# Re-timing of the Pool queue's row gathers and row returns in the first expert pass

A Trainium2 kernel in raw Bass, reviewed for correctness before it was run.

## The reference

~~~python
import numpy as np
import jax
import jax.numpy as jnp
def _softmax(x, axis=-1):
    return jax.nn.softmax(x, axis=axis)
def _gelu(x):
    return jax.nn.gelu(x, approximate=True)
def _silu(x):
    return jax.nn.silu(x)
def _sigmoid(x):
    return jax.nn.sigmoid(x)
def _layernorm(x, axis=-1, eps=1e-05):
    m = jnp.mean(x, axis=axis, keepdims=True)
    v = jnp.var(x, axis=axis, keepdims=True)
    return (x - m) / jnp.sqrt(v + eps)
def _scatter_add(tgt, idx, src, axis=0):
    return tgt.at[idx].add(src)
def _segment_sum(src, seg, n):
    return jax.ops.segment_sum(src, seg, n)
kernel_name = 'mk_macaron_d1_jaxref_r8_b66e17'
def setup_inputs(seed: int=0):
    np.random.seed(seed)
    _w = jnp.asarray
    def _L0_attn_setup():
        import jax, jax.numpy as jnp
        import numpy as np
        D_MODEL, N_HEADS, D_FF = (128, 16, 512)
        SCALE = 0.1
        NUM_BITS = 8
        LEVELS = 1 << NUM_BITS
        HALF = LEVELS // 2
        MAX_EXP = 4
        EPS = 1e-05
        def pow2_weight(key, shape, max_exp=MAX_EXP):
            k1, k2 = jax.random.split(key)
            sign = jax.random.randint(k1, shape, -1, 2).astype(jnp.float32)
            e = jax.random.randint(k2, shape, max_exp, max_exp + 4).astype(jnp.float32)
            return sign * jnp.exp2(-e)
        def _layernorm(x, g, b):
            mu = jnp.mean(x, axis=-1, keepdims=True)
            var = jnp.var(x, axis=-1, keepdims=True)
            return (x - mu) * jax.lax.rsqrt(var + EPS) * g + b
        def _lookup_act(x):
            grid = (jnp.arange(LEVELS, dtype=jnp.float32) - HALF) * SCALE
            table = jax.nn.gelu(grid)
            idx = jnp.clip(jnp.round(x / SCALE).astype(jnp.int32) + HALF, 0, LEVELS - 1)
            return table[idx]
        def _linear_attention(x, wq, wk, wv, wo):
            B, S, D = x.shape
            H, Dh = (N_HEADS, D // N_HEADS)
            q = (x @ wq).reshape(B, S, H, Dh)
            k = (x @ wk).reshape(B, S, H, Dh)
            v = (x @ wv).reshape(B, S, H, Dh)
            phi_q = jax.nn.elu(q) + 1.0
            phi_k = jax.nn.elu(k) + 1.0
            kv = jnp.einsum('bshd,bshe->bhde', phi_k, v)
            z = jnp.sum(phi_k, axis=1)
            num = jnp.einsum('bshd,bhde->bshe', phi_q, kv)
            den = jnp.einsum('bshd,bhd->bsh', phi_q, z)[..., None] + 1e-06
            out = (num / den).reshape(B, S, D)
            return out @ wo
        key = jax.random.key(seed)
        ks = jax.random.split(key, 8)
        x = jax.random.normal(ks[0], (4, 256, D_MODEL), dtype=jnp.float32)
        return {'x': x, 'ln1_g': jnp.ones((D_MODEL,), jnp.float32), 'ln1_b': jnp.zeros((D_MODEL,), jnp.float32), 'wq': pow2_weight(ks[1], (D_MODEL, D_MODEL)), 'wk': pow2_weight(ks[2], (D_MODEL, D_MODEL)), 'wv': pow2_weight(ks[3], (D_MODEL, D_MODEL)), 'wo': pow2_weight(ks[4], (D_MODEL, D_MODEL)), 'ln2_g': jnp.ones((D_MODEL,), jnp.float32), 'ln2_b': jnp.zeros((D_MODEL,), jnp.float32), 'w1': pow2_weight(ks[5], (D_MODEL, D_FF)), 'w2': pow2_weight(ks[6], (D_FF, D_MODEL))}
    _L0_attn_in = _L0_attn_setup()
    def _L0_ffn_setup():
        import jax, jax.numpy as jnp
        import numpy as np
        D_MODEL = 128
        D_FF = 512
        N_EXPERTS = 8
        INIT_SCALE = 0.1
        def _trunc_normal(key, shape, std):
            return std * jax.random.truncated_normal(key, -2.0, 2.0, shape, dtype=jnp.float32)
        key = jax.random.key(seed)
        ks = jax.random.split(key, 5)
        x = jax.random.normal(ks[0], (4, 128, D_MODEL), dtype=jnp.float32)
        router_W = _trunc_normal(ks[1], (D_MODEL, N_EXPERTS), INIT_SCALE / np.sqrt(D_MODEL))
        router_b = jnp.zeros((N_EXPERTS,), dtype=jnp.float32)
        W1 = _trunc_normal(ks[2], (N_EXPERTS, D_MODEL, D_FF), INIT_SCALE / np.sqrt(D_MODEL))
        b1 = jnp.zeros((N_EXPERTS, D_FF), dtype=jnp.float32)
        W2 = _trunc_normal(ks[3], (N_EXPERTS, D_FF, D_MODEL), INIT_SCALE / np.sqrt(D_FF))
        b2 = jnp.zeros((N_EXPERTS, D_MODEL), dtype=jnp.float32)
        return {'x': x, 'router_W': router_W, 'router_b': router_b, 'W1': W1, 'b1': b1, 'W2': W2, 'b2': b2}
    _L0_ffn_in = _L0_ffn_setup()
    _d = {'L0_attn_x': _L0_attn_in['x'], 'L0_attn_ln1_g': _L0_attn_in['ln1_g'], 'L0_attn_ln1_b': _L0_attn_in['ln1_b'], 'L0_attn_wq': _L0_attn_in['wq'], 'L0_attn_wk': _L0_attn_in['wk'], 'L0_attn_wv': _L0_attn_in['wv'], 'L0_attn_wo': _L0_attn_in['wo'], 'L0_attn_ln2_g': _L0_attn_in['ln2_g'], 'L0_attn_ln2_b': _L0_attn_in['ln2_b'], 'L0_attn_w1': _L0_attn_in['w1'], 'L0_attn_w2': _L0_attn_in['w2'], 'L0_ffn_router_W': _L0_ffn_in['router_W'], 'L0_ffn_router_b': _L0_ffn_in['router_b'], 'L0_ffn_W1': _L0_ffn_in['W1'], 'L0_ffn_b1': _L0_ffn_in['b1'], 'L0_ffn_W2': _L0_ffn_in['W2'], 'L0_ffn_b2': _L0_ffn_in['b2']}
    _x0 = _d['L0_attn_x']
    _d['L0_attn_x'] = jax.random.normal(jax.random.fold_in(jax.random.key(seed), 1), (4, 512, 128), dtype=_x0.dtype)
    del _x0
    return _d
def reference(L0_attn_x, L0_attn_ln1_g, L0_attn_ln1_b, L0_attn_wq, L0_attn_wk, L0_attn_wv, L0_attn_wo, L0_attn_ln2_g, L0_attn_ln2_b, L0_attn_w1, L0_attn_w2, L0_ffn_router_W, L0_ffn_router_b, L0_ffn_W1, L0_ffn_b1, L0_ffn_W2, L0_ffn_b2):
    def _L0_attn_ref(x, ln1_g, ln1_b, wq, wk, wv, wo, ln2_g, ln2_b, w1, w2):
        import jax, jax.numpy as jnp
        import numpy as np
        D_MODEL, N_HEADS, D_FF = (128, 16, 512)
        SCALE = 0.1
        NUM_BITS = 8
        LEVELS = 1 << NUM_BITS
        HALF = LEVELS // 2
        MAX_EXP = 4
        EPS = 1e-05
        def pow2_weight(key, shape, max_exp=MAX_EXP):
            k1, k2 = jax.random.split(key)
            sign = jax.random.randint(k1, shape, -1, 2).astype(jnp.float32)
            e = jax.random.randint(k2, shape, max_exp, max_exp + 4).astype(jnp.float32)
            return sign * jnp.exp2(-e)
        def _layernorm(x, g, b):
            mu = jnp.mean(x, axis=-1, keepdims=True)
            var = jnp.var(x, axis=-1, keepdims=True)
            return (x - mu) * jax.lax.rsqrt(var + EPS) * g + b
        def _lookup_act(x):
            grid = (jnp.arange(LEVELS, dtype=jnp.float32) - HALF) * SCALE
            table = jax.nn.gelu(grid)
            idx = jnp.clip(jnp.round(x / SCALE).astype(jnp.int32) + HALF, 0, LEVELS - 1)
            return table[idx]
        def _linear_attention(x, wq, wk, wv, wo):
            B, S, D = x.shape
            H, Dh = (N_HEADS, D // N_HEADS)
            q = (x @ wq).reshape(B, S, H, Dh)
            k = (x @ wk).reshape(B, S, H, Dh)
            v = (x @ wv).reshape(B, S, H, Dh)
            phi_q = jax.nn.elu(q) + 1.0
            phi_k = jax.nn.elu(k) + 1.0
            kv = jnp.einsum('bshd,bshe->bhde', phi_k, v)
            z = jnp.sum(phi_k, axis=1)
            num = jnp.einsum('bshd,bhde->bshe', phi_q, kv)
            den = jnp.einsum('bshd,bhd->bsh', phi_q, z)[..., None] + 1e-06
            out = (num / den).reshape(B, S, D)
            return out @ wo
        x = x + _linear_attention(_layernorm(x, ln1_g, ln1_b), wq, wk, wv, wo)
        h = _layernorm(x, ln2_g, ln2_b)
        x = x + _lookup_act(h @ w1) @ w2
        return x
    def _L0_ffn_ref(x, router_W, router_b, W1, b1, W2, b2):
        import jax, jax.numpy as jnp
        import numpy as np
        D_MODEL = 128
        D_FF = 512
        N_EXPERTS = 8
        INIT_SCALE = 0.1
        def _trunc_normal(key, shape, std):
            return std * jax.random.truncated_normal(key, -2.0, 2.0, shape, dtype=jnp.float32)
        logits = jnp.einsum('bsd,de->bse', x.astype(jnp.float32), router_W) + router_b
        probs = jax.nn.softmax(logits, axis=-1)
        top1 = jnp.argmax(probs, axis=-1)
        mask = jax.nn.one_hot(top1, N_EXPERTS, dtype=x.dtype)
        gates = mask * probs.astype(x.dtype)
        h = jax.nn.relu(jnp.einsum('bsd,edf->besf', x, W1) + b1[:, None, :])
        y = jnp.einsum('besf,efd->besd', h, W2) + b2[:, None, :]
        out = jnp.einsum('bse,besd->bsd', gates, y)
        return out
    x = L0_attn_x
    x = x + 0.5 * _L0_ffn_ref(_layernorm(x, axis=-1), L0_ffn_router_W, L0_ffn_router_b, L0_ffn_W1, L0_ffn_b1, L0_ffn_W2, L0_ffn_b2)
    x = x + _L0_attn_ref(_layernorm(x, axis=-1), L0_attn_ln1_g, L0_attn_ln1_b, L0_attn_wq, L0_attn_wk, L0_attn_wv, L0_attn_wo, L0_attn_ln2_g, L0_attn_ln2_b, L0_attn_w1, L0_attn_w2)
    x = x + 0.5 * _L0_ffn_ref(_layernorm(x, axis=-1), L0_ffn_router_W, L0_ffn_router_b, L0_ffn_W1, L0_ffn_b1, L0_ffn_W2, L0_ffn_b2)
    return x
_drawn_inputs = setup_inputs
def setup_inputs(seed=0):
    import zlib
    import numpy as np
    out = dict(_drawn_inputs(seed))
    spreads = {'L0_attn_ln1_g': (1.0, 0.6),
     'L0_attn_ln1_b': (0.0, 0.8),
     'L0_attn_ln2_g': (1.0, 0.6),
     'L0_attn_ln2_b': (0.0, 2.0),
     'L0_ffn_router_b': (0.0, 0.719),
     'L0_ffn_b1': (0.0, 0.8),
     'L0_ffn_b2': (0.0, 0.708)}
    factors = {'L0_attn_wq': 8.0,
     'L0_attn_wk': 8.0,
     'L0_attn_wv': 8.0,
     'L0_attn_wo': 8.0,
     'L0_ffn_router_W': 6.52,
     'L0_ffn_W1': 8.0,
     'L0_ffn_W2': 8.0}
    for name, (base, spread) in spreads.items():
        noise = np.random.default_rng([zlib.crc32(name.encode()), seed]).standard_normal(out[name].shape)
        drawn = base * np.exp(spread * noise) if base else spread * noise
        out[name] = jnp.asarray(drawn.astype(out[name].dtype))
    for name, factor in factors.items():
        out[name] = (out[name] * factor).astype(out[name].dtype)
    return out
~~~

## The kernel before

This version passed the check below.

Parts that the change does not touch are left out, as marked.

~~~python
import numpy as np
import concourse.bass as bass
from concourse import mybir
from contextlib import ExitStack
P = 128
D = 128
B = 4
S = 512
TOK = B * S
T = TOK // P
GT = S // P
NG = T // GT
NE = 8
F = 512
FC = F // P
H = 16
DH = D // H
LEVELS = 256
HALF = LEVELS // 2
NT = (TOK + NE * (P - 1)) // P
NV = NG * NE
TPE = TOK // P
TPE_BITS = TPE.bit_length() - 1
UPTO = [(S * (g + 1) + NE * (P - 1)) // P for g in range(NG)]
BACK = {17: (0, 1), 18: (2, 3), 20: (4, 5), 21: (6, 7)}
PICKED = 2 * GT
PARTS = 2
NV1 = PARTS * NE
SURE = (TOK - S - NE * (P - 1) + P - 1) // P
CODES = NE * TPE + 1
ALIGNED = 32
MEAN_AT, RSTD_AT, TOK_AT, LG_AT = D, D + 1, D + 2, D + 4
PW = LG_AT + NE
FILL = CODES * P * PW // P
UNROLL = 8
RING = 4
FIRST = 3
LEAD = 4
AHEAD = UNROLL + 2
UNPACED, STEP, PACED_BACK = 5, 1.53, 2
FILL_AT, FILL_PARTS = 10, 4
ROWS_BY_ACT = 4
ROWS_BY_POOL = 3
POOL_ROWS = 2
W2_BY_ACT = 3
H1_BY_POOL = 2
WARM_START, WARM_FRONT, WARM_ROUTE, WARM_GATHER, WARM_STEP, WARM_TAIL = 14, 6, 16, 14, 6, 10
EPS = 1e-5
MAGIC = 1.5 * 2.0 ** 23
W1_AT, B1_AT, B2_AT, W2_AT, EW = 0, F, F + FC, F + FC + D, F + FC + D + FC * D
CW = W2_AT
def bc(ap, shape):
    return ap.broadcast_to(list(shape))
def macaron_kernel(nc, x_d, g1_d, b1_d, wq_d, wk_d, wv_d, wo_d, g2_d, b2_d, w1_d, w2_d,
                   rw_d, rb_d, ew1_d, eb1_d, ew2_d, eb2_d, out_d):
    f32, bf16, f16 = mybir.dt.float32, mybir.dt.bfloat16, mybir.dt.float16
    i16, i32, u32 = mybir.dt.int16, mybir.dt.int32, mybir.dt.uint32
    ALU, ACT, AX = mybir.AluOpType, mybir.ActivationFunctionType, mybir.AxisListType.X
    x_v = x_d.rearrange("b (p j) d -> p b j d", j=GT)
    xn_scr = nc.dram_tensor("xn_scratch", [TOK, D], f32, kind="Internal").ap()
    xn_scr_v = xn_scr.rearrange("(b p j) d -> p b j d", b=NG, j=GT)
    slot_scr = nc.dram_tensor("slot_scratch", [NT * P, D], f32, kind="Internal").ap()
    slot_scr_v = slot_scr.rearrange("(k p) d -> p k d", p=P)
    row_scr = nc.dram_tensor("row_scratch", [CODES * P, PW], f32, kind="Internal").ap()
    row_scr_v = row_scr.rearrange("(c p) w -> c p w", p=P)
    row_fill_v = row_scr.rearrange("(p r) w -> p (r w)", p=P)
    out_rows = out_d.rearrange("b s d -> (b s) d")
    ctx = ExitStack()
    with ctx:
        def sb(name, shape, dt=f32):
            return ctx.enter_context(nc.sbuf_tensor(name, shape, dt))
        def sem(name):
            return ctx.enter_context(nc.semaphore(name))
        x = sb("x", [P, T, D])
        xi = sb("xi", [P, T, D])
        xn = sb("xn", [P, T, D])
        stat = sb("stat", [P, GT, 6])
        mv = sb("mv", [P, T, 2])
        vin = sb("vin", [P, 2, GT, 2])
        rstd = sb("rstd", [P, T, 2])
        nmean = sb("nmean", [P, 2, GT, 1])
        avar = sb("avar", [P, T, 2])
        alog = sb("alog", [P, T, 2])
        aguess = sb("aguess", [P, T, 2])
        astep = sb("astep", [P, GT, 2])
        shift = sb("shift", [P, T, 2])
        wq = sb("wq", [D, D])
        wkv = sb("wkv", [D, 2 * D])
        wo = sb("wo", [D, D])
        w1 = sb("w1", [D, F])
        w2 = sb("w2", [P, FC, D])
        rw = sb("rw", [D, NE])
        rwc = sb("rwc", [D, NE])
        avg = sb("avg", [P, P])
        rb = sb("rb", [P, NE])
        gb = sb("gb", [D, 4])
        eb1r = sb("eb1r", [NE * FC, P])
        ew = sb("ew", [P, NE, EW])
        ident = sb("ident", [P, P])
        ones_bf = sb("ones_bf", [P, P], bf16)
        before = sb("before", [P, P], bf16)
        bmask = sb("bmask", [P, H, DH])
        hmask = sb("hmask", [P, H])
        prefer = sb("prefer", [P, NE])
        rowid = sb("rowid", [P, P], f16)
        tileid = sb("tileid", [P, NT])
        token1 = sb("token1", [P, T])
        mhalf = sb("mhalf", [P, GT, 2])
        sel_end = sb("sel_end", [NV, NG, NE])
        sel_gap = sb("sel_gap", [NV, NG, NE])
        sel_step = sb("sel_step", [NV, NG, NE])
        add_step = sb("add_step", [NV, 2])
        whole = sb("whole", [1, NV])
        whole1 = sb("whole1", [1, NV1])
        ecapb = sb("ecapb", [P, GT, NE], bf16)
        ones_v = sb("ones_v", [NV, P])
        xnT = sb("xnT", [D, T, P])
        lg = sb("lg", [P, T, NE])
        lmax = sb("lmax", [P, T])
        ex = sb("ex", [P, T, NE])
        key = sb("key", [P, T, NE])
        kmax = sb("kmax", [P, T])
        oh = sb("oh", [P, T, NE], bf16)
        psum_e = sb("psum_e", [P, T])
        gate = sb("gate", [P, T])
        eid = sb("eid", [P, NT], i32)
        codei = sb("codei", [P, NT], i32)
        v3 = sb("v3", [P, T, NE])
        pos = sb("pos", [P, T])
        qf = sb("qf", [P, T])
        rf = sb("rf", [P, T])
        inq = sb("inq", [P, T, NT], f16)
        hits = sb("hits", [P, 1])
        sums = sb("sums", [P, NG, NE])
        tcol = sb("tcol", [NV, 1])
        inv = sb("inv", [NV, NT])
        kq = sb("kq", [P, T, NT])
        ktok = sb("ktok", [P, T])
        posu = sb("posu", [P, T], u32)
        inr = sb("inr", [P, T, P], f16)
        off_row = sb("off_row", [P, ROWS_BY_ACT, P], f16)
        minus_token1 = sb("minus_token1", [P, T])
        srcu = sb("srcu", [P, NT], u32)
        Xg = sb("Xg", [P, UNROLL, D])
        ewc_own = sb("ewc_own", [P, UNROLL, CW])
# ... lines 146 to 176 left out
        bank = [ctx.enter_context(nc.psum_tensor(f"bank{i}", [P, 512], f32)) for i in range(8)]
# ... lines 178 to 213 left out
        code_ps = sem("code_ps")
        posu_ready = sem("posu_ready")
        inr_ready = sem("inr_ready")
        rf_ready = sem("rf_ready")
# ... lines 218 to 223 left out
        ewc_in = [sem(f"ewc_in{u}") for u in range(UNROLL)]
        xg_T = sem("xg_T")
        xT_ready = sem("xT_ready")
        h_ps = sem("h_ps")
        last_ps = sem("last_ps")
        hT_ready = sem("hT_ready")
# ... lines 230 to 287 left out
        PICKS = [[(0, 2), (2, 2)], [(g, 1) for g in range(NG)]]
        def picks(m, g=NG - 1):
            return m * len(PICKS[0]) + 1 + [first + n > g for first, n in PICKS[m]].index(True)
        LN = [(kind, b) for kind in ("m0", "l", "m1") for b in range(B)]
        LN_AT = {k: i + 1 for i, k in enumerate(LN)}
# ... lines 293 to 311 left out
        def tiles_of(g):
            return UPTO[g] - (UPTO[g - 1] if g else 0)
        def load_w2(eng, experts):
            for e in experts:
                eng.dma_start(ew[:, e, W2_AT:EW].rearrange("p (c d) -> p c d", d=D),
                              ew2_d[e, :, :].rearrange("(c p) d -> p c d", p=P)).then_inc(w2_in, 16)
        def up_bank(k, c):
            return bank[6] if k + 1 == NT and c >= FC // 2 else bank[2 + k % 2]
        def xn_bank(m, g):
            return 0 if m else g % 2
        def hidden_bank(c):
            return bank[(2, 3, 4, 1)[c]]
        def row_bank(b, j):
            return bank[(7, 6, 1, 3)[j]] if b + 1 == B else bank[6 + b % 2]
        def logits_bank(m, g):
            return 5 if m or g < 2 else 6
        block = ctx.enter_context(nc.Block(no_gpsimd_drain=True))
        @block.sync
        def _(sp):
# ... lines 331 to 349 left out
            for k in range(NT):
# ... lines 351 to 353 left out
                if k >= FIRST:
                    sp.wait_ge(xg_T, max(1, k - LEAD))
                if k >= UNROLL:
                    sp.wait_ge(y_ready, 1 + k - UNROLL)
# ... lines 358 to 376 left out
            for k in range(FIRST, NT):
# ... lines 378 to 383 left out
                if k >= UNROLL:
                    sp.wait_ge(out_done[t.ahead], 16 * t.round)
                    load_rows(sp, t, codes[k])
                    sp.wait_ge(o_ready, 1 + k - UNROLL)
                sp.wait_ge(xg_T, NT + max(1, k - LEAD))
                load_weights(t, expert_of(codes[k]))
            for u in range(UNROLL):
                sp.wait_ge(out_done[u], 16 * uses(u))
        @block.gpsimd
        def _(pool):
            chain = [0]
            def link(ins):
                chain[0] += 1
                ins.then_inc(pool_chain, 1)
                pool.wait_ge(pool_chain, chain[0])
            g = nc.gpsimd
            g.memset(ident[:, :], 0.0).then_inc(pool_chain, 1)
            g.memset(ones_bf[:, :], 1.0).then_inc(pool_chain, 1)
            g.memset(bmask[:, :, :], 1.0).then_inc(pool_chain, 1)
            g.memset(hmask[:, :], 1.0).then_inc(pool_chain, 1)
            g.memset(before[:, :], 1.0).then_inc(pool_chain, 1)
            g.memset(avg[:, :], 1.0 / D).then_inc(pool_chain, 1)
            g.memset(sel_end[:, :, :], 1.0).then_inc(pool_chain, 1)
            g.memset(sel_gap[:, :, :], 1.0).then_inc(pool_chain, 1)
            g.memset(sel_step[:, :, :], 0.0).then_inc(pool_chain, 1)
            g.memset(add_step[:, 0:1], 0.0).then_inc(pool_chain, 1)
            g.memset(add_step[:, 1:2], float(TPE)).then_inc(pool_chain, 1)
            g.memset(ones_v[:, :], 1.0).then_inc(pool_chain, 1)
            g.memset(whole[:, :], (P - 1.0) / P - 0.498046875).then_inc(pool_chain, 1)
            g.memset(whole1[:, NE:NV1], -0.498046875).then_inc(pool_chain, 1)
            g.memset(whole1[:, 0:NE], (P - 1.0) / P - 0.498046875).then_inc(pool_chain, 1)
            chain[0] += 15
            g.memset(mhalf[:, :, :], -0.5).then_inc(const_ready, 1)
            pool.wait_ge(pool_chain, chain[0])
            g.affine_select(out=ident[:, :], in_=ident[:, :], compare_op=ALU.not_equal, fill=1.0, base=0,
                            pattern=[[-1, P]], channel_multiplier=1).then_inc(const_ready, 1)
            g.iota(prefer[:, :], [[-1, NE]], base=NE, channel_multiplier=0,
                   allow_small_or_imprecise_dtypes=True).then_inc(const_ready, 1)
            g.affine_select(out=before[:, :], in_=before[:, :], compare_op=ALU.is_gt, fill=0.0, base=0,
                            pattern=[[1, P]], channel_multiplier=-1).then_inc(const_ready, 1)
            def where(t, op, base, pattern, p, fill):
                return g.affine_select(out=t, in_=t, compare_op=op, fill=fill, base=base, pattern=pattern,
                                       channel_multiplier=p)
            last_e = add_step[:, 1:2]
            def end_selectors():
                g.iota(ecapb[:, :, :], [[0, GT], [TOK, NE]], base=0, channel_multiplier=0,
                       allow_small_or_imprecise_dtypes=True).then_inc(const_ready, 1)
                link(where(sel_end[:, :, :], ALU.is_ge, -NE * (NG - 1), [[NE, NG], [0, NE]], 1, 0.0))
                link(where(sel_end[:, :, :], ALU.is_ge, NE * (NG + 1) - 1, [[-NE, NG], [0, NE]], -1, 0.0))
                link(where(sel_gap[:, :, :], ALU.is_ge, -NE * (NG - 1) - 1, [[NE, NG], [-1, NE]], 1, 0.0))
                link(where(sel_gap[:, :, :], ALU.is_ge, NE * NG, [[-NE, NG], [1, NE]], -1, 0.0))
                g.tensor_tensor(out=sel_end[:, :, :], in0=sel_end[:, :, :], in1=sel_gap[:, :, :], op=ALU.subtract
                                ).then_inc(const_ready, 1)
            def step_selectors():
                link(where(sel_step[:, :, :], ALU.not_equal, -NE * (NG - 1), [[NE, NG], [-1, NE]], 1, -1.0))
                link(where(sel_step[:, :, 0:NE - 1], ALU.not_equal, -NE * NG - 1, [[NE, NG], [-1, NE - 1]], 1, 1.0))
                where(sel_step[:, :, NE - 1:NE], ALU.not_equal, -NE * (NG - 1), [[NE, NG], [0, 1]], 1, 1.0
                      ).then_inc(const_ready, 1)
            def first_rstd(n):
                ts = slice(n * GT, (n + 1) * GT)
                pool.wait_ge(stats_ready, n + 1)
                link(g.tensor_scalar(vin[:, n % 2, :, 0:1], mv[:, ts, 1:2], 1.0, EPS, ALU.mult, ALU.add))
                g.tensor_tensor(out=rstd[:, ts, 0:1], in0=vin[:, n % 2, :, 0:1], in1=mhalf[:, :, 0:1], op=ALU.pow
                                ).then_inc(rstd_ready, 1)
            def normaliser(at):
                kind, n = LN[at]
                pool.wait_ge(stats_ready, at + 1)
                a, ts = at % 2, slice(n * GT, (n + 1) * GT)
                v = pay[:, ts, RSTD_AT:RSTD_AT + 1] if kind == "m1" else mv[:, ts, 1:2]
                g.tensor_scalar(vin[:, a, :, 0:1], v, 1.0, EPS, ALU.mult, ALU.add).then_inc(pool_chain, 1)
                chain[0] += 1
                if kind == "m1":
                    pool.wait_ge(pool_chain, chain[0])
                    g.tensor_tensor(out=v, in0=vin[:, a, :, 0:1], in1=mhalf[:, :, 0:1], op=ALU.pow).then_inc(rstd_ready, 1)
                    return
                if kind == "l":
                    g.tensor_scalar(nmean[:, a, :, :], mv[:, ts, 0:1], -1.0, None, ALU.mult).then_inc(pool_chain, 1)
                    chain[0] += 1
                    pool.wait_ge(pool_chain, chain[0])
                    link(g.tensor_tensor(out=rstd[:, ts, 0:1], in0=vin[:, a, :, 0:1], in1=mhalf[:, :, 0:1], op=ALU.pow))
                    g.tensor_tensor(out=shift[:, ts, 0:1], in0=rstd[:, ts, 0:1], in1=nmean[:, a, :, :],
                                    op=ALU.mult).then_inc(rstd_ready, 1)
                    return
                pool.wait_ge(pool_chain, chain[0])
                g.tensor_tensor(out=rstd[:, ts, 0:1], in0=vin[:, a, :, 0:1], in1=mhalf[:, :, 0:1], op=ALU.pow
                                ).then_inc(rstd_ready, 1)
            end_selectors()
            pool.wait_ge(const_ready, 2)
            for n in range(NG):
                first_rstd(n)
            step_selectors()
            for i in range(NG):
                at = where(last_e, ALU.not_equal, -(NE * (i + 1) - 1), [[0, 1]], 1, -float(TPE * (NE - 1)))
                if i + 1 < NG:
                    link(at)
            at.then_inc(const_ready, 1)
            g.iota(rowid[:, :], [[1, P]], base=0, channel_multiplier=0,
                   allow_small_or_imprecise_dtypes=True).then_inc(const_ready, 1)
            g.iota(tileid[:, :], [[1, NT]], base=0, channel_multiplier=0,
                   allow_small_or_imprecise_dtypes=True).then_inc(const_ready, 1)
            g.iota(token1[:, :].rearrange("p (b j) -> p b j", j=GT), [[S, NG], [1, GT]], base=1, channel_multiplier=GT,
                   allow_small_or_imprecise_dtypes=True).then_inc(const_ready, 1)
            g.iota(minus_token1[:, :].rearrange("p (b j) -> p b j", j=GT), [[-S, NG], [-1, GT]], base=-1,
                   channel_multiplier=-GT, allow_small_or_imprecise_dtypes=True).then_inc(const_ready, 1)
            for t in range(POOL_ROWS * GT, (POOL_ROWS + 1) * GT):
                last = g.tensor_scalar(xn[:, t, :], x[:, t, :], mv[:, t, 0:1], rstd[:, t, 0:1], ALU.subtract, ALU.mult)
            last.then_inc(xn_by_pool, 1)
            pool.wait_ge(rf_ready, 1)
            for t in range(T - ROWS_BY_ACT - ROWS_BY_POOL, T - ROWS_BY_ACT):
                g.tensor_scalar(inr[:, t, :], rowid[:, :], rf[:, t:t + 1], token1[:, t:t + 1], ALU.is_equal, ALU.mult
                                ).then_inc(inr_by_pool, 1)
            for m_, pat in ((bmask[:, :, :], [[-DH, H], [0, DH]]), (hmask[:, :], [[-DH, H]])):
                link(g.affine_select(out=m_, in_=m_, compare_op=ALU.is_ge, fill=0.0, base=0,
                                     pattern=pat, channel_multiplier=1))
                g.affine_select(out=m_, in_=m_, compare_op=ALU.is_ge, fill=0.0, base=DH - 1,
                                pattern=[[-s_, n_] for s_, n_ in pat], channel_multiplier=-1).then_inc(const_ready, 1)
            g.memset(pay[:, :, TOK_AT + 1:LG_AT], 0.0).then_inc(pay_ready, 1)
            g.iota(pay[:, :, TOK_AT:TOK_AT + 1].bitcast(i32).squeeze(2).rearrange("p (b j) -> p b j", j=GT),
                   [[S, NG], [1, GT]], base=0, channel_multiplier=GT).then_inc(pay_ready, 1)
            g.memset(vx[:, :, :, D:D + 1], 1.0).then_inc(ones_ready, 1)
            def paced(n):
                half = max(0, int(STEP * n)) - 1
                pool.wait_ge(xg_T, GT + half // 2)
                if half % 2:
                    pool.wait_ge(h_ps, GT - 1 + half // 2)
            def move_rows():
                def gather(k):
                    g.indirect_dma_start(out=Xg[:, k % UNROLL, :], out_offset=None, in_=xn_scr,
                                         in_offset=bass.IndirectOffsetOnAxis(ap=srcu[:, k:k + 1], axis=0)
                                         ).then_inc(g_in[k % UNROLL], 16)
                for b in range(NG):
                    pool.wait_ge(xn_stored[b], 16)
                pool.wait_ge(src_ready, 1)
                for k in range(NT):
                    if k >= UNPACED:
                        paced(k - UNPACED)
                    gather(k)
                    if FILL_AT <= k < FILL_AT + FILL_PARTS:
                        ts = slice((k - FILL_AT) * GT, (k - FILL_AT + 1) * GT)
                        g.memset(xn[:, ts, :], 1.0).then_inc(fill_ready, 1)
                pool.wait_ge(posu_ready, 1)
            def bring_back(group, j):
                t = group * GT + j
                if j == 0:
                    pool.wait_ge(y_stored[group], 16 * tiles_of(group))
                if group < PACED_BACK:
                    paced(NT - UNPACED + t)
                elif group + 1 < NG:
                    pool.wait_ge(y_ready, min(NT - 1, UPTO[group] + 1 + j))
                g.indirect_dma_start(out=Yg[:, t, :], out_offset=None, in_=slot_scr[0:UPTO[group] * P, :],
                                     in_offset=bass.IndirectOffsetOnAxis(ap=posu[:, t:t + 1], axis=0)
                                     ).then_inc(yb_in[group], 16)
            def first_rows(b):
                pool.wait_ge(a_ready, b + 1)
                pool.wait_ge(h1T_ps, b - 1)
                for t in range(b * GT, b * GT + H1_BY_POOL):
                    last = g.tensor_scalar(h1[:, b % 2, t % GT, :], x[:, t, :], rstd[:, t, 1:2], shift[:, t, 1:2],
                                           ALU.mult, ALU.add)
                last.then_inc(h1_by_pool, 1)
            def second_rows(b):
                pool.wait_ge(rstd_ready, LN_AT["l", b])
                if b == 0:
                    pool.wait_ge(h1T_ps, 3)
                else:
                    pool.wait_ge(h2T_ps, b - 1)
                for t in range(b * GT, (b + 1) * GT):
                    last = g.tensor_scalar(h1[:, b % 2, t % GT, :], xi[:, t, :], rstd[:, t, 0:1], shift[:, t, 0:1],
                                           ALU.mult, ALU.add)
                last.then_inc(h2_by_pool, 1)
            def residuals(b):
                if b % 2 == 0:
                    pool.wait_ge(h2_by_pool, 1 + b // 2)
                else:
                    pool.wait_ge(h2_ready, 1 + b // 2)
                g.tensor_tensor(out=xi[:, b * GT:(b + 1) * GT, :], in0=xi[:, b * GT:(b + 1) * GT, :],
                                in1=x[:, b * GT:(b + 1) * GT, :], op=ALU.add).then_inc(res_ready, 1)
            def scatter_rows(b, part=range(GT)):
                pool.wait_ge(pos_ready, b + 1)
                for j in part:
                    t = b * GT + j
                    g.indirect_dma_start(out=row_scr, out_offset=bass.IndirectOffsetOnAxis(ap=posu1[:, t:t + 1], axis=0),
                                         in_=pay[:, t, :], in_offset=None).then_inc(scattered[b], 16)
            def store_rows():
                for k in range(NT):
                    t = Tile(k)
                    pool.wait_ge(o_ready, k + 1)
                    g.indirect_dma_start(
                        out=out_rows, in_=ysb[:, k, :], in_offset=None, bounds_check=TOK - 1, oob_is_err=False,
                        out_offset=bass.IndirectOffsetOnAxis(ap=Xp[:, t.ahead, TOK_AT:TOK_AT + 1].bitcast(u32), axis=0)
                        ).then_inc(out_done[t.ahead], 16)
            move_rows()
            for b in range(B):
                for j in range(GT):
                    bring_back(b, j)
            pool.wait_ge(w_in, 16 * 10)
            g.tensor_scalar(gb[:, 2:4], gb[:, 2:4], 10.0, None, ALU.mult).then_inc(gb_ready, 1)
            first_rows(2)
            g.tensor_scalar(ew[:, :, B1_AT:W2_AT], ew[:, :, B1_AT:W2_AT], 0.5, None, ALU.mult).then_inc(b2_halved, 1)
            first_rows(3)
            normaliser(LN_AT["l", 0] - 1)
            second_rows(0)
            normaliser(LN_AT["l", 1] - 1)
            residuals(0)
            normaliser(LN_AT["l", 2] - 1)
            second_rows(2)
            residuals(1)
            normaliser(LN_AT["l", 3] - 1)
            residuals(2)
            normaliser(LN_AT["m1", 0] - 1)
            residuals(B - 1)
            pool.wait_ge(fill_done, 16 * len(range(0, FILL, T * D)))
            for b in range(1, B):
                ahead_of = GT // 2 if b + 1 < B else 1
                scatter_rows(b - 1, range(ahead_of))
                normaliser(LN_AT["m1", b] - 1)
                scatter_rows(b - 1, range(ahead_of, GT))
            scatter_rows(B - 1)
            store_rows()
        @block.scalar
        def _(act):
            A = nc.scalar.activation
            def take_xn(m, g):
                act.wait_ge(xnT_ps, m * NG + g + 1)
                A(xnT[:, g * GT:(g + 1) * GT, :], bank[xn_bank(m, g)][:, :], ACT.Copy).then_inc(xnT_ready, 1)
            def take_last_xn():
                for n, bk in enumerate((0, 4)):
                    act.wait_ge(xnT_ps, 2 * NG + n)
                    A(xnT[:, T - GT + 2 * n:T - GT + 2 * n + 2, :], bank[bk][:, 2 * n * P:(2 * n + 2) * P], ACT.Copy
                      ).then_inc(xnT_ready, 1)
            def exponentials():
                act.wait_ge(lg_ready, picks(0))
                A(ex[:, :, :], lg[:, :, :], ACT.Exp).then_inc(ex_ready, 1)
            def chances(k):
                t = Tile(k)
                act.wait_ge(xp_in[t.ahead], 16 * (1 + t.round))
                A(ex1[:, t.ahead, :], Xp[:, t.ahead, LG_AT:PW], ACT.Exp).then_inc(ex1_ready, 1)
            def experts(m):
                for k in range(NT):
                    t = Tile(k)
                    if k + 1 < NT:
                        act.wait_ge(h_ps, m * (NT - 1) + 1 + t.k)
                    for c in range(FC):
                        if k + 1 == NT and c % 2 == 0:
                            act.wait_ge(last_ps, m * FC // 2 + 1 + c // 2)
                        last = A(hT[:, t.slot, c * P:(c + 1) * P], up_bank(k, c)[:, c * P:(c + 1) * P],
                                 ACT.Relu, scale=0.5 if m else 1.0, bias=ewc[t.ahead][:, B1_AT + c:B1_AT + c + 1])
                    last.then_inc(hT_ready, 1)
                    if m == 1:
                        chances(k)
                    elif k == 19:
                        guess_rstd(0)
                    elif k == 20:
                        normal1(0, range(2))
                    elif k == 21:
                        normal1(0, range(2, GT))
            def normal1(b, part=range(GT)):
                act.wait_ge(a_ready, b + 1)
                for j in part:
                    t = b * GT + j
                    last = A(h1[:, b % 2, j, :], x[:, t, :], ACT.Identity, scale=rstd[:, t, 1:2], bias=shift[:, t, 1:2])
                if part[-1] == GT - 1:
                    last.then_inc(h1_ready, 1)
            def guess_rstd(b):
                ts = slice(b * GT, (b + 1) * GT)
                act.wait_ge(a_var, 2 * (b + 1))
                A(alog[:, ts, :], avar[:, ts, :], ACT.Ln).then_inc(a_log, 1)
                act.wait_ge(a_log, b + 1)
                A(aguess[:, ts, :], alog[:, ts, :], ACT.Exp, scale=-0.5).then_inc(a_guess, 1)
            def renormalise(g):
                act.wait_ge(shift_ready, g + 1)
                for t in range(g * GT, (g + 1) * GT):
                    last = A(xn[:, t, :], x[:, t, :], ACT.Identity, scale=rstd[:, t, 0:1], bias=shift[:, t, 0:1])
                last.then_inc(xn_ready, 1)
            def store_xn(g):
                if g == POOL_ROWS:
                    act.wait_ge(xn_by_pool, 1)
                else:
                    act.wait_ge(xn_ready, 1 + g - (g > POOL_ROWS))
                act.dma_start(xn_scr_v[:, g, :, :], xn[:, g * GT:(g + 1) * GT, :]).then_inc(xn_stored[g], 16)
            def row_hits():
                act.wait_ge(const_ready, 12)
                act.wait_ge(rf_ready, 1)
                for n, t in enumerate(range(T - ROWS_BY_ACT, T)):
                    last = A(off_row[:, n, :], rowid[:, :], ACT.Abs, scale=-1.0, bias=rf[:, t:t + 1])
                last.then_inc(off_ready, 1)
                act.wait_ge(off_ready, 1)
                for n, t in enumerate(range(T - ROWS_BY_ACT, T)):
                    A(inr[:, t, :], off_row[:, n, :], ACT.Relu, scale=minus_token1[:, t:t + 1], bias=token1[:, t:t + 1]
                      ).then_inc(inr_by_act, 1)
            act.dma_start(rw[:, :], rw_d).then_inc(rw_in, 16)
            nc.scalar.preload_act_table_set("natural_log_exp_and_others")
            for g in range(NG):
                take_xn(0, g)
            renormalise(0)
            renormalise(1)
            store_xn(0)
            store_xn(1)
# ... lines 681 to 778 left out
        def _(pe):
# ... lines 780 to 785 left out
            def turn_xn(m, g):
                if m == 0:
                    pe.wait_ge(x_in[g], 16)
                else:
                    pe.wait_ge(x3_ready, g + 1)
                    pe.wait_ge(h2T_ready, B)
                if g >= 2 - m:
                    pe.wait_ge(xnT_ready, m * NG + g - 1 + m)
                for j in range(GT):
                    t = g * GT + j
                    last = nc.tensor.transpose(bank[xn_bank(m, g)][:, j * P:(j + 1) * P],
                                               pay[:, t, 0:D] if m else x[:, t, :], ident[:, :])
                last.then_inc(xnT_ps, 1)
            def turn_last(j):
                pe.wait_ge(x3_ready, NG + j)
                if j == 0:
                    pe.wait_ge(xnT_ready, 2 * NG - 1)
                turned = nc.tensor.transpose(bank[0 if j < 2 else 4][:, j * P:(j + 1) * P],
                                             pay[:, T - GT + j, 0:D], ident[:, :])
                if j % 2 == 1:
# ... lines 806 to 814 left out
            def logits(m, g):
                pe.wait_ge(xnT_ready, m * NG + g + 1)
                pe.wait_ge(rwc_ready, 1)
                if m == 1 and g >= 1:
                    pe.wait_ge(pos_ready, g)
                at = 0 if m else g % 2 * GT
                for j in range(GT):
                    last = mm(bank[logits_bank(m, g)][:, (at + j) * NE:(at + j + 1) * NE], xnT[:, g * GT + j, :], rwc[:, :], start=True, stop=True)
                last.then_inc(logits_ps, 1)
            def ranks():
                R = bank[3]
# ... lines 826 to 863 left out
            def ranks1(b):
                ts = slice(b * GT, (b + 1) * GT)
                R = bank[5][:, GT * NE:2 * GT * NE]
# ... lines 867 to 903 left out
            def sources():
                pe.wait_ge(inq_ready, 1)
                for t in range(T):
                    if t < T - ROWS_BY_ACT - ROWS_BY_POOL:
                        pe.wait_ge(inr_ready, t + 1)
                    elif t < T - ROWS_BY_ACT:
                        pe.wait_ge(inr_by_pool, t + 1 - (T - ROWS_BY_ACT - ROWS_BY_POOL))
                    else:
                        pe.wait_ge(inr_by_act, t + 1 - (T - ROWS_BY_ACT))
                    last = mm(bank[4][:, 0:NT], inr[:, t, :], inq[:, t, :], start=t == 0, stop=t == T - 1)
# ... lines 914 to 919 left out
            def experts(m, e):
                def turn(k):
                    t = Tile(k)
                    if m == 0:
                        pe.wait_ge(g_in[t.ahead], 16 * (1 + t.round))
                    else:
                        pe.wait_ge(xg_ready, t.k + 1)
                    nc.tensor.transpose(bank[t.parity][:, 0:P], Xg[:, t.ahead, :], ident[:, :]).then_inc(xg_T, 1)
                def up(k):
                    t = Tile(k)
# ... lines 930 to 936 left out
                    if k + 1 < NT:
                        last.then_inc(h_ps, 1)
                def down(k):
                    t = Tile(k)
# ... lines 941 to 943 left out
                    if k + 1 == NT:
                        pe.wait_ge(o_ready if m else y_ready, t.k - 1)
                    for c in range(FC):
                        last = mm(bank[4 + t.parity][:, 0:D], hT[:, t.slot, c * P:(c + 1) * P],
                                  ew[:, bass.ds(e[k], 1), W2_AT + c * D:W2_AT + (c + 1) * D].squeeze(1), start=c == 0, stop=c == FC - 1)
                    last.then_inc(y_ps, 1)
                turn(0)
                keep_warm(2 if m else 1)
                up(0)
                turn(1)
# ... lines 954 to 984 left out
            def turn1(b):
                if b == 1:
                    pe.wait_ge(h1_by_dve, 1)
                else:
                    pe.wait_ge(h1_by_pool, b - 1)
                    pe.wait_ge(h1_ready, b)
# ... lines 991 to 1036 left out
            def turn2(b):
                if b % 2 == 0:
                    pe.wait_ge(h2_by_pool, 1 + b // 2)
                else:
                    pe.wait_ge(h2_ready, 1 + b // 2)
                if b >= 1:
# ... lines 1043 to 1054 left out
            def down2(b):
                if b >= 2:
                    pe.wait_ge(x3_ready, 3 if b + 1 == B else b - 1)
                pe.wait_ge(act_ready, (b + 1) * FC)
                for j in range(GT):
# ... lines 1060 to 1071 left out
            for b in range(B):
                keys_values(b)
                queries(b)
                if b == 0:
                    turn1(1)
                    sum_kv(b)
                else:
                    turn_att(b - 1)
                    sum_kv(b)
                    project(b - 1)
                    if b + 1 < B:
                        turn1(b + 1)
                    else:
                        turn2(0)
                numerators(b)
# ... lines 1087 to 1115 left out
        def _(dve):
# ... lines 1117 to 1134 left out
            def pick(m, g, n=1):
                ts, nt = slice(g * GT, (g + n) * GT), n * GT
                lg_at = pay[:, ts, LG_AT:PW] if m else lg[:, ts, :]
                scale = pay[:, ts, RSTD_AT:RSTD_AT + 1] if m else rstd[:, ts, 0:1]
                dve.wait_ge(logits_ps, m * NG + g + n)
                dve.wait_ge(rstd_ready, LN_AT[f"m{m}", g + n - 1])
# ... lines 1141 to 1174 left out
            def route():
# ... lines 1176 to 1182 left out
                R = bank[3]
# ... lines 1184 to 1208 left out
                v.scalar_tensor_tensor(out=posu[:, :], in0=ktok[:, :], scalar=float(P), in1=rf[:, :],
                                       op0=ALU.mult, op1=ALU.add).then_inc(posu_ready, 1)
                gates()
            def place(b):
                ts = slice(b * GT, (b + 1) * GT)
                R = bank[5][:, GT * NE:2 * GT * NE].rearrange("p (t e) -> p t e", e=NE)
# ... lines 1215 to 1235 left out
            def experts(m):
                def take_x(k):
                    t = Tile(k)
                    dve.wait_ge(xg_T, m * NT + 1 + t.k)
                    v.tensor_copy(xT[:, t.slot, :], bank[t.parity][:, 0:P]).then_inc(xT_ready, 1)
                def take_y(k):
                    t = Tile(k)
                    dve.wait_ge(y_ps, m * NT + 1 + t.k)
                    if m == 0:
                        v.tensor_tensor(out=ysb[:, t.k, :], in0=bank[4 + t.parity][:, 0:D],
                                        in1=ewc[t.ahead][:, B2_AT:W2_AT], op=ALU.add).then_inc(y_ready, 1)
                    else:
                        dve.wait_ge(dve_chain, rest_done[k])
                        v.scalar_tensor_tensor(out=ysb[:, k, :], in0=bank[4 + t.parity][:, 0:D],
                                               scalar=gate1[:, k:k + 1], in1=ysb[:, k, :], op0=ALU.mult, op1=ALU.add
                                               ).then_inc(o_ready, 1)
                def normal(k):
                    t = Tile(k)
                    dve.wait_ge(xp_in[t.ahead], 16 * (1 + t.round))
                    if k >= UNROLL:
                        dve.wait_ge(xg_T, NT + 1 + k - UNROLL)
                    v.tensor_scalar(Xg[:, t.ahead, :], Xp[:, t.ahead, 0:D], Xp[:, t.ahead, MEAN_AT:MEAN_AT + 1],
                                    Xp[:, t.ahead, RSTD_AT:RSTD_AT + 1], ALU.subtract, ALU.mult).then_inc(xg_ready, 1)
# ... lines 1259 to 1481 left out
_INS = ['L0_attn_x', 'L0_attn_ln1_g', 'L0_attn_ln1_b', 'L0_attn_wq', 'L0_attn_wk', 'L0_attn_wv', 'L0_attn_wo',
        'L0_attn_ln2_g', 'L0_attn_ln2_b', 'L0_attn_w1', 'L0_attn_w2', 'L0_ffn_router_W', 'L0_ffn_router_b',
        'L0_ffn_W1', 'L0_ffn_b1', 'L0_ffn_W2', 'L0_ffn_b2']
_OUTS = [((B, S, D), 'float32')]
def kernel(**inputs):
# ... lines 1487 to 1492 left out
    for name in _INS:
        a = _np.ascontiguousarray(inputs[name])
        arrays[f"in_{name}_dram"] = a
        args.append(nc.dram_tensor(f"in_{name}_dram", a.shape, _mybir.dt.from_np(a.dtype), kind="ExternalInput").ap())
    for i, (shape, dtype) in enumerate(_OUTS):
        dt = _mybir.dt.from_np(_np.dtype(dtype))
        args.append(nc.dram_tensor(f"out_{i}_dram", shape, dt, kind="ExternalOutput").ap())
# ... lines 1500 to 1504 left out
~~~

## The change

The change moves the return of the first token group's expert outputs ahead of the last three row gathers on the Pool queue, so that work on those rows can start while tiles 20 to 22 are still in progress. One pacing sequence numbers all paced DMAs in their new order: gathers up to 19, the four rows of group 0, gathers 20 to 22, then group 1. The slope of the pacing is raised to 1.75 and its offset lowered by one tile, so that the DMAs are released at a rate that suits the new order.

~~~diff
--- before.py
+++ after.py
@@ -36,9 +36,9 @@
 RING = 4
 FIRST = 3
 LEAD = 4
 AHEAD = UNROLL + 2
-UNPACED, STEP, PACED_BACK = 5, 1.53, 2
+UNPACED, STEP, PACED_BACK, BACK_AT = 5, 1.75, 2, 20
 FILL_AT, FILL_PARTS = 10, 4
 ROWS_BY_ACT = 4
 ROWS_BY_POOL = 3
 POOL_ROWS = 2
@@ -502,11 +502,11 @@
                    [[S, NG], [1, GT]], base=0, channel_multiplier=GT).then_inc(pay_ready, 1)
             g.memset(vx[:, :, :, D:D + 1], 1.0).then_inc(ones_ready, 1)
             def paced(n):
                 half = max(0, int(STEP * n)) - 1
-                pool.wait_ge(xg_T, GT + half // 2)
+                pool.wait_ge(xg_T, GT - 1 + half // 2)
                 if half % 2:
-                    pool.wait_ge(h_ps, GT - 1 + half // 2)
+                    pool.wait_ge(h_ps, GT - 2 + half // 2)
             def move_rows():
                 def gather(k):
                     g.indirect_dma_start(out=Xg[:, k % UNROLL, :], out_offset=None, in_=xn_scr,
                                          in_offset=bass.IndirectOffsetOnAxis(ap=srcu[:, k:k + 1], axis=0)
@@ -514,21 +514,24 @@
                 for b in range(NG):
                     pool.wait_ge(xn_stored[b], 16)
                 pool.wait_ge(src_ready, 1)
                 for k in range(NT):
+                    if k == BACK_AT:
+                        pool.wait_ge(posu_ready, 1)
+                        for j in range(GT):
+                            bring_back(0, j)
                     if k >= UNPACED:
-                        paced(k - UNPACED)
+                        paced(k - UNPACED + (GT if k >= BACK_AT else 0))
                     gather(k)
                     if FILL_AT <= k < FILL_AT + FILL_PARTS:
                         ts = slice((k - FILL_AT) * GT, (k - FILL_AT + 1) * GT)
                         g.memset(xn[:, ts, :], 1.0).then_inc(fill_ready, 1)
-                pool.wait_ge(posu_ready, 1)
             def bring_back(group, j):
                 t = group * GT + j
                 if j == 0:
                     pool.wait_ge(y_stored[group], 16 * tiles_of(group))
                 if group < PACED_BACK:
-                    paced(NT - UNPACED + t)
+                    paced((NT if group else BACK_AT) - UNPACED + t)
                 elif group + 1 < NG:
                     pool.wait_ge(y_ready, min(NT - 1, UPTO[group] + 1 + j))
                 g.indirect_dma_start(out=Yg[:, t, :], out_offset=None, in_=slot_scr[0:UPTO[group] * P, :],
                                      in_offset=bass.IndirectOffsetOnAxis(ap=posu[:, t:t + 1], axis=0)
@@ -571,9 +574,9 @@
                         out=out_rows, in_=ysb[:, k, :], in_offset=None, bounds_check=TOK - 1, oob_is_err=False,
                         out_offset=bass.IndirectOffsetOnAxis(ap=Xp[:, t.ahead, TOK_AT:TOK_AT + 1].bitcast(u32), axis=0)
                         ).then_inc(out_done[t.ahead], 16)
             move_rows()
-            for b in range(B):
+            for b in range(1, B):
                 for j in range(GT):
                     bring_back(b, j)
             pool.wait_ge(w_in, 16 * 10)
             g.tensor_scalar(gb[:, 2:4], gb[:, 2:4], 10.0, None, ALU.mult).then_inc(gb_ready, 1)
~~~

## The check

The check is the build for the chip, then a run in the instruction-level simulator with its race detector on. The run must end, and the outputs must be finite and agree with the reference within bounds. The ways it can end:

A. it passes
B. a data race: two accesses to the same memory (SBUF, PSUM or DRAM) that nothing orders, a PSUM bank conflict among them
C. a semaphore race: a wait that different increments can meet, or an increment or clear that is not ordered with a wait and can change what the wait sees
D. deadlock or hang: instructions wait on each other for ever, whether the build finds the cycle, the simulator stops, or the run times out
E. NaN or inf turns up in an output or on the way
F. wrong values: finite, but they differ from the reference by more than the check allows
G. a read of memory that was never written or still holds another tile's data, or an access out of bounds
H. the build refuses the kernel: no space, an operand or instruction that the hardware rules do not allow, or a check of the builder such as low-precision accumulation
I. the chip stops the program with an error

## The review, before the run

Constants: `NT` = 3064 // 128 = 23, `GT` = 4, `UNROLL` = 8, `UPTO` = 11, 15, 19, 23.

**Pacing thresholds against increments (riskiest).** `xg_T` gains one per `turn(k)`, so the first expert pass takes it to exactly 23. Other waits confirm this count: DVE uses `xg_T, m * NT + 1 + t.k` and SP uses `NT + max(1, k - LEAD)`. `h_ps` gains one per tile except the last, so it reaches 22 in that pass.

The new `paced(n)` waits for `xg_T >= GT - 1 + half // 2`, with `half = int(1.75 * n) - 1` for these n. Group 1 calls it with n = `NT - UNPACED + t`, which is 22 to 25:
- t=4, n=22: half 37, so `xg_T` >= 21 and `h_ps` >= 20. Reachable.
- t=5, n=23: half 39, so 22 and 21. Reachable.
- t=6, n=24: half 41, so 23 and 22. These are exactly the totals of the pass.
- t=7, n=25: int(43.75) = 43, half 42, so `xg_T` >= 3 + 21 = **24**.

Only `turn(0)` of the second expert pass can supply the 24th increment. That turn waits on `xg_ready`. `xg_ready` comes from DVE's `normal(0)`, which needs rows that Pool itself scatters in `scatter_rows`, later in the same Pool program. PE cannot even get that far. `turn1(2)` waits on `h1_by_pool` >= 1, which comes from `first_rows(2)`, and Pool issues that after the blocked `bring_back(1, 3)`. The cycle is closed.

The old code gave int(38.25) = 38, half 37, so `xg_T` >= 22 and `h_ps` >= 21, both reachable. The steeper slope outweighs the lowered offset at the end of the sequence.

**`Xg` reuse.** Gather k overwrites the slot that `turn(k-8)` read, so it needs `xg_T` >= k-7. k=8 waits for 5 (needs 1), k=15 for 11 (needs 8), k=19 for 14 (needs 12). k=20, 21 and 22 wait for 19, 20 and 20 (need 13, 14, 15). Safe. None of these waits needs a tile not yet gathered.

**Group 0 moved early.** At k=20, gathers 0 to 19 are already issued. The four returns wait for `xg_T` >= 15, 16, 17 and 18, and for `h_ps` >= 14 and 15 on the first two. All are reachable from those gathers. The old version asked for up to 19, so the group 0 rows listed in `BACK` are not held longer by pacing.

**`slot_scr` and `y_stored[0]`.** The wait is still 16 * 11, covering tiles 0 to 10, and the read is still limited to `slot_scr[0:UPTO[group] * P, :]`. SP's visible waits are at most `xg_T` >= 18 and `y_ready` >= 15, at k=22. Gathers 0 to 19 allow both, so the stores of tiles 0 to 10 are not cut off.

**`posu`.** `posu_ready` is now waited for at k=20, before its first reader. Group 1 and later follow in the same Pool order.

**Loop coverage.** The tail now runs `range(1, B)`, so each group's `yb_in` still gets four DMAs, 64 in all. `bring_back` is defined before `move_rows()` is called, so the closure resolves.

**Fill memsets.** `xn` parts are filled at k = 10 to 13, after all `xn_stored` waits. Unchanged.

**Numerics, shapes, dtypes.** No arithmetic or access pattern changes. The omitted definition of `Yg` is an unseen item. Its writes move earlier, but they remain behind `y_stored[0]`.

The place that deserves least trust is `paced(...)` in `bring_back` for group 1, j=3, whose threshold exceeds the pass's 23 increments.

Chances: A 2%, B 1%, C 1%, D 94%, E 0%, F 1%, G 1%, H 0%, I 0%.

Forecast: D.

## The result

The version deadlocked.

~~~text
DeadlockException: Deadlock detected!
simulate(): machine quiescent with 57 timeline(s) still parked — deadlock:
  core 0 I-1232: parked on SemWait { wait: SyncWait { sync_type: semaphore, id: 167, ant_name: Some("xg_T"), wait_mode: sem_ge_imm, wait_value: Some(24), wait_reg: None }, receive_overhead_ns: 8 }
  core 0 I-1669: parked on SemWait { wait: SyncWait { sync_type: semaphore, id: 183, ant_name: Some("a_var"), wait_mode: sem_ge_imm, wait_value: Some(4), wait_reg: None }, receive_overhead_ns: 8 }
  core 0 I-1671: parked on DeviceAcquire { device: Engine { engine: Activation, component: WAIT_STAGE }, role: OTHER, parts: DeviceParts { mask: 65535, mode: 0 } }
  core 0 I-1673: parked on DeviceAcquire { device: Engine { engine: Activation, component: WAIT_STAGE }, role: OTHER, parts: DeviceParts { mask: 65535, mode: 0 } }
  core 0 I-1674: parked on DeviceAcquire { device: Engine { engine: Activation, component: WAIT_STAGE }, role: OTHER, parts: DeviceParts { mask: 65535, mode: 0 } }
  core 0 I-1676: parked on DeviceAcquire { device: Engine { engine: Activation, component: WAIT_STAGE }, role: OTHER, parts: DeviceParts { mask: 65535, mode: 0 } }
  core 0 I-1678: parked on DeviceAcquire { device: Engine { engine: Activation, component: WAIT_STAGE }, role: OTHER, parts: DeviceParts { mask: 65535, mode: 0 } }
  core 0 I-1679: parked on DeviceAcquire { device: Engine { engine: Activation, component: WAIT_STAGE }, role: OTHER, parts: DeviceParts { mask: 65535, mode: 0 } }
  core 0 I-1681: parked on DeviceAcquire { device: Engine { engine: Activation, component: WAIT_STAGE }, role: OTHER, parts: DeviceParts { mask: 65535, mode: 0 } }
  core 0 I-1683: parked on DeviceAcquire { device: Engine { engine: Activation, component: WAIT_STAGE }, role: OTHER, parts: DeviceParts { mask: 65535, mode: 0 } }
  core 0 I-1688: parked on DeviceAcquire { device: Engine { engine: Activation, component: ISSUE_QUEUE }, role: OTHER, parts: DeviceParts { mask: 65535, mode: 0 } }
  core 0 I-3122: parked on DeviceAcquire { device: Engine { engine: PE, component: WAIT_STAGE }, role: OTHER, parts: DeviceParts { mask: 65535, mode: 0 } }
  core 0 I-3122: parked on SemWait { wait: SyncWait { sync_type: semaphore, id: 173, ant_name: Some("y_ready"), wait_mode: sem_ge_imm, wait_value: Some(23), wait_reg: None }, receive_overhead_ns: 29 }
  core 0 I-3123: parked on DeviceAcquire { device: Engine { engine: PE, component: WAIT_STAGE }, role: OTHER, parts: DeviceParts { mask: 65535, mode: 0 } }
  core 0 I-
~~~

## The repair

A later version passed the same check. Against the failing version:

~~~diff
--- before.py
+++ after.py
@@ -31,19 +31,19 @@
 ALIGNED = 32
 MEAN_AT, RSTD_AT, TOK_AT, LG_AT = D, D + 1, D + 2, D + 4
 PW = LG_AT + NE
 FILL = CODES * P * PW // P
 UNROLL = 8
 RING = 4
 FIRST = 3
 LEAD = 4
 AHEAD = UNROLL + 2
-UNPACED, STEP, PACED_BACK, BACK_AT = 5, 1.75, 2, 20
+UNPACED, STEP, PACED_BACK, BACK_AT, LAST_HALF = 5, 1.75, 2, 20, 36
 FILL_AT, FILL_PARTS = 10, 4
 ROWS_BY_ACT = 4
 ROWS_BY_POOL = 3
 POOL_ROWS = 2
 W2_BY_ACT = 3
 H1_BY_POOL = 2
 WARM_START, WARM_FRONT, WARM_ROUTE, WARM_GATHER, WARM_STEP, WARM_TAIL = 14, 6, 16, 14, 6, 10
 EPS = 1e-5
 MAGIC = 1.5 * 2.0 ** 23
@@ -496,19 +496,19 @@
                 link(g.affine_select(out=m_, in_=m_, compare_op=ALU.is_ge, fill=0.0, base=0,
                                      pattern=pat, channel_multiplier=1))
                 g.affine_select(out=m_, in_=m_, compare_op=ALU.is_ge, fill=0.0, base=DH - 1,
                                 pattern=[[-s_, n_] for s_, n_ in pat], channel_multiplier=-1).then_inc(const_ready, 1)
             g.memset(pay[:, :, TOK_AT + 1:LG_AT], 0.0).then_inc(pay_ready, 1)
             g.iota(pay[:, :, TOK_AT:TOK_AT + 1].bitcast(i32).squeeze(2).rearrange("p (b j) -> p b j", j=GT),
                    [[S, NG], [1, GT]], base=0, channel_multiplier=GT).then_inc(pay_ready, 1)
             g.memset(vx[:, :, :, D:D + 1], 1.0).then_inc(ones_ready, 1)
             def paced(n):
-                half = max(0, int(STEP * n)) - 1
+                half = min(max(0, int(STEP * n)) - 1, LAST_HALF)
                 pool.wait_ge(xg_T, GT - 1 + half // 2)
                 if half % 2:
                     pool.wait_ge(h_ps, GT - 2 + half // 2)
             def move_rows():
                 def gather(k):
                     g.indirect_dma_start(out=Xg[:, k % UNROLL, :], out_offset=None, in_=xn_scr,
                                          in_offset=bass.IndirectOffsetOnAxis(ap=srcu[:, k:k + 1], axis=0)
                                          ).then_inc(g_in[k % UNROLL], 16)
                 for b in range(NG):
~~~

## Which parts matter

Each of these was run through the same check:

- only the part of the repair at lines 40 to 40 (from `UNPACED, STEP, PACED_BACK, BACK_AT = 5, 1.75, 2, 20`) of the failing version: deadlocked, as before

## Why

**The fault.** Four lines make it together:

- `UNPACED, STEP, PACED_BACK, BACK_AT = 5, 1.75, 2, 20`
- `half = max(0, int(STEP * n)) - 1` with `pool.wait_ge(xg_T, GT - 1 + half // 2)`
- `paced((NT if group else BACK_AT) - UNPACED + t)`

`NT` is 23 and `GT` is 4, so group 1 (t = 4 to 7) calls `paced` with n = 22 to 25.

| t | n | half | xg_T >= | h_ps >= |
|---|---|---|---|---|
| 4 | 22 | 37 | 21 | 20 |
| 5 | 23 | 39 | 22 | 21 |
| 6 | 24 | 41 | 23 | 22 |
| 7 | 25 | 42 | 24 | none |

`turn(k)` adds one to `xg_T` for each tile. The DVE wait `m * NT + 1 + t.k` shows that a pass gives 23, so the first pass cannot supply a 24th.

The last row already had n = 25 before the change. There `int(1.53 * 25)` is 38 and half is 37, which asked for 4 + 18 = 22. The steeper slope added more than the lowered offset removed. The new order of the returns did not change this n.

**Waiter and holder.** The waiter is `bring_back(1, 3)` on Pool. In Pool's code it comes after `move_rows()` and before `first_rows(2)`, the later normalisers and `scatter_rows`.

The 24th increment is `turn(0)` of the second pass on PE. Before that pass lies the attention loop, where `turn1(2)` waits `pe.wait_ge(h1_by_pool, b - 1)`. That increment is issued by `first_rows(2)`, which stands behind the blocked Pool wait. So Pool waits for PE, and PE needs work that Pool has not reached.

**The message.** The first entry is parked on `xg_T` with `wait_value: Some(24)`. The Activation wait of `a_var` for 4 matches `2 * (b + 1)` with b = 1, the batch whose rows 4 to 7 are not all back. A PE instruction is parked on `y_ready` for 23, so `y_ready` stands at 22 or less and the first pass's last output has not been taken. `BACK` lists rows 6 and 7 under tile 21. This fits a DVE that waits for row 7 before it can take the last output, but that wait is neither printed nor in the log shown.

**The repair.** `half = min(max(0, int(STEP * n)) - 1, LAST_HALF)` removes the fault. With `LAST_HALF` at 36, the four group 1 calls all wait for `xg_T` >= 3 + 18 = 21 and skip `h_ps`.

The gathers are untouched: their largest n is 21, where half is 35. The slot protection of `Xg` is therefore as it was.

This is a cure. The threshold now lies within the pass's own count, and the data order of group 1 still rests on `y_stored[0]` (waited for earlier on Pool), `y_stored[1]` and `posu_ready`. The constant alone is not enough: the run with only the line 40 part deadlocked as before, because nothing used the new name. The clamp needs both lines.

**Not settled.** The first entry names no engine, and 24 also occurs in second-pass waits on SP (`NT + max(1, k - LEAD)`, k = 3 to 5) and on DVE. The arithmetic, and a repair that changes only `paced`, point to Pool. If I-1232 is Pool's, the waits at t = 4 to 6 had been met. The log is cut off, so the DVE's position is unknown.

## On a chip

A chip would hang too: the threshold is a fixed 24 and the only instruction that could raise the count that far lies behind the wait, whatever the timing. This rests on the code; "Debugging Trainium Hangs" in the Trainium skill lists unsatisfiable semaphore waits among the usual causes of kernel hangs. No chip run is shown.

## The review in hindsight

The review was right about the letter and the place. The deciding step was to work out all four group 1 thresholds and set them against the pass's total: "int(43.75) = 43, half 42, so `xg_T` >= 3 + 21 = **24**", against 23 increments. Stopping at t=6, where the values are "exactly the totals of the pass", would have suggested that the sequence just fits.

It then closed the cycle through `first_rows(2)` and `turn1(2)`, both printed. The log shows a PE instruction parked on `y_ready` for 23, so PE may have stopped before `turn1(2)`. That wait stands in left-out lines, and the review had already said that PE cannot get to the second pass. The cycle holds either way.

The review did not note that 24 is also a legitimate second-pass threshold on SP and DVE. That matters only for reading the log's first entry.

## What to carry to other kernels

When a wait threshold comes from a formula with a slope, evaluate it at the last index of every caller and compare it with the number of increments that can happen without anything the waiter issues after that wait. Here a lower offset with a steeper slope passed the total only at the final row. A wait used purely for pacing can still deadlock. The repair here clamps it below the phase's total; with such a clamp, check that the increments still asked for do not themselves depend on work behind the wait, and that no data order or buffer reuse relied on the higher threshold.
